# A change to a kernel

A Trainium2 kernel in raw Bass. Each change is traced through the code before it is run; then its result is given, and at the end why.

## The kernel

This version passes the check below. Parts that the changes do not touch are left out, as marked.

~~~python
from collections import namedtuple
from contextlib import ExitStack
import concourse.bass as bass
from concourse import mybir
F32 = mybir.dt.float32
F32R = mybir.dt.float32r
ALU = mybir.AluOpType
ACT = mybir.ActivationFunctionType
AX = mybir.AxisListType
Batch = namedtuple("Batch", "half slot")
def number(b):
    return 2 * b.half + b.slot
def done(b, per=1, k=None):
    return per * number(b) + (per if k is None else k)
def wait(eng, sem, count):
    if not isinstance(count, int) or count > 0:
        eng.wait_ge(sem, count)
def build(nc, x, ctx, Wq, bq, Wk, bk, Wv, bv, Wo, bo, W1, b1, W2, b2,
          ln_q_g, ln_q_b, ln_ff_g, ln_ff_b, gamma, beta, out):
    P = 128
    B, LQ, D = x.shape
    LK = ctx.shape[1]
    FF = W1.shape[1]
    H = 16
    DH = D // H
    QT = LQ // P
    KD = D // P
    PAIRS = H // 2
    NU = FF // (2 * P)
    BANK = 512
    VW = 32
    SQ = 32
    KVW = D + 2
    PARTS = 3
    LN_EPS = 1e-5
    Z_EPS = 1e-6
    SCALE = float(DH) ** -0.5
    assert QT == 2 and KD == 2 and B % 2 == 0 and B >= 10 and QT * D == BANK and SCALE == 0.25
    es = ExitStack()
    with es:
        def sb(name, shape, dt=F32):
            return es.enter_context(nc.sbuf_tensor(name, shape, dt))
        def sem(name):
            return es.enter_context(nc.semaphore(name))
        wq_hi, wq_lo = sb("wq_hi", [P, KD, D], F32R), sb("wq_lo", [P, KD, D], F32R)
        wkv_hi, wkv_lo = sb("wkv_hi", [P, KD, 2 * D], F32R), sb("wkv_lo", [P, KD, 2 * D], F32R)
        wo_hi, wo_lo = sb("wo_hi", [P, KD, D], F32R), sb("wo_lo", [P, KD, D], F32R)
        w1_hi, w1_lo = sb("w1_hi", [P, KD, FF], F32R), sb("w1_lo", [P, KD, FF], F32R)
        w2_hi, w2_lo = sb("w2_hi", [P, FF // P, D], F32R), sb("w2_lo", [P, FF // P, D], F32R)
        cols = sb("cols", [P, 7, KD])
        q_gain = sb("q_gain", [P, KD])
        tilt = sb("tilt", [P, 2, KD])
        q_tilt_wide, ff_tilt_wide = sb("q_tilt_wide", [P, KD, P]), sb("ff_tilt_wide", [P, KD, P])
        q_tilt_row, ff_tilt_row = sb("q_tilt_row", [1, P]), sb("ff_tilt_row", [1, P])
        ones = sb("ones", [P, LQ])
        bv_wide = sb("bv_wide", [P, KD, P])
        bo_all, b2_all = sb("bo_all", [P, D]), sb("b2_all", [P, D])
        gamma_all, beta_all = sb("gamma_all", [P, D]), sb("beta_all", [P, D])
        ident = sb("ident", [P, P])
        minus_half = sb("minus_half", [P, QT])
        xs = sb("xs", [P, 2, QT, D])
        cs = sb("cs", [LK, 2, D])
        x_bo = sb("x_bo", [P, QT, D])
        stats = sb("stats", [P, 3, QT, 6])
        mv = sb("mv", [P, 3, QT, 2])
        var_eps = sb("var_eps", [P, 3, QT])
        rstd = sb("rstd", [P, 3, QT])
        xn = sb("xn", [P, QT, D])
        xT_hi, xT_lo = sb("xT_hi", [P, KD, LQ], F32R), sb("xT_lo", [P, KD, LQ], F32R)
        cT_hi, cT_lo = sb("cT_hi", [P, KD, LK], F32R), sb("cT_lo", [P, KD, LK], F32R)
        q_hi, q_lo = sb("q_hi", [P, KD, LQ], F32R), sb("q_lo", [P, KD, LQ], F32R)
        k_rows = sb("k_rows", [LK, D])
        k_hi, k_lo = sb("k_hi", [P, KD, LK], F32R), sb("k_lo", [P, KD, LK], F32R)
        q_stack = sb("q_stack", [P, 2, PAIRS, LQ], F32R)
        k_stack = sb("k_stack", [P, 2, PAIRS, LK], F32R)
        v_aug = sb("v_aug", [LK, 2, H, VW])
        neg_max = sb("neg_max", [P, H, QT])
        maxT_hi, maxT_lo = sb("maxT_hi", [H * QT, P], F32R), sb("maxT_lo", [H * QT, P], F32R)
        probs_all = sb("probs_all", [P, H, LQ])
        probs = probs_all[0:LK]
        den_inv = sb("den_inv", [P, H // 4, LQ // SQ])
        cnT = sb("cnT", [P, KD, LQ])
        cnT_hi, cnT_lo = sb("cnT_hi", [P, KD, LQ], F32R), sb("cnT_lo", [P, KD, LQ], F32R)
        k_phi = sb("k_phi", [LK, D])
        c_hi, c_lo = sb("c_hi", [LK, 2, KVW], F32R), sb("c_lo", [LK, 2, KVW], F32R)
        kp_hi, kp_lo = sb("kp_hi", [LK, D], F32R), sb("kp_lo", [LK, D], F32R)
        kv_hi, kv_lo = sb("kv_hi", [P, 2, KD, KVW], F32R), sb("kv_lo", [P, 2, KD, KVW], F32R)
        x1, hn = sb("x1", [P, QT, D]), sb("hn", [P, QT, D])
        x1_b2 = sb("x1_b2", [P, 2, QT, D])
        hT_hi, hT_lo = sb("hT_hi", [P, KD, LQ], F32R), sb("hT_lo", [P, KD, LQ], F32R)
        late = sb("late", [P, 2 * BANK + 2 * QT * D])
        th = late[:, 0:2 * BANK].rearrange("p (u n) -> p u n", u=2)
        act_f = sb("act_f", [P, NU, BANK])
        a_hi, a_lo = sb("a_hi", [P, NU, BANK], F32R), sb("a_lo", [P, NU, BANK], F32R)
        x2, q_phi = (late[:, 2 * BANK + i * QT * D:2 * BANK + (i + 1) * QT * D].rearrange("p (t e) -> p t e", t=QT)
                     for i in range(2))
        qpT_hi, qpT_lo = sb("qpT_hi", [P, KD, LQ], F32R), sb("qpT_lo", [P, KD, LQ], F32R)
        z_den, z_inv = sb("z_den", [P, QT]), sb("z_inv", [P, QT])
        x3_tiles = sb("x3_tiles", [P, 4, QT, D])
        x3, y, yg, y_out = (x3_tiles[:, i] for i in range(4))
        mean_rstd, shift = sb("mean_rstd", [P, 3, QT]), sb("shift", [P, 3, QT])
        wq_raw = hn
        cn = hn[:].rearrange("p t (n w) -> p t n w", w=SQ)
        bo_row = probs[0:1].rearrange("o h q -> o (h q)")[:, 0:D]
        b1_row = x1_b2[0:1].rearrange("o s t e -> o (s t e)")
        bq_row = cnT[0:1, 0]
        w1_in = act_f[:].rearrange("p u (i n) -> p (u i n)", i=2).rearrange("p (k n) -> p k n", k=KD)
        w2_in = late[:].rearrange("p (c n) -> p c n", n=D)
        wqkvo_in = x3_tiles[:].rearrange("p i t e -> p (i t e)").rearrange("p (i k n) -> p i k n", i=4, k=KD)
        S = es.enter_context(nc.psum_tensor("S", [P, 4, BANK], F32))
        X = es.enter_context(nc.psum_tensor("X", [P, 4, BANK], F32))
        wq_loaded, wkv_loaded, bq_loaded, bk_loaded, w2_loaded, dense_small_loaded = (
            sem(n) for n in ("wq_loaded", "wkv_loaded", "bq_loaded", "bk_loaded", "w2_loaded", "dense_small_loaded"))
        gain_loaded, wo_w1_loaded, b1_loaded, rows_loaded = sem("gain_loaded"), sem("wo_w1_loaded"), sem("b1_loaded"), sem("rows_loaded")
        passed, ones_set, wq_ordered, fixed_set, ident_set = (
            sem(n) for n in ("passed", "ones_set", "wq_ordered", "fixed_set", "ident_set"))
        k_fixed, a_late = sem("k_fixed"), sem("a_late")
        bq_ps, b1_ps, rows_ps, w_hid, dense_hid, gain_set, proj_set = (
            sem(n) for n in ("bq_ps", "b1_ps", "rows_ps", "w_hid", "dense_hid", "gain_set", "proj_set"))
        q_tilt_set, ff_tilt_set, q_tilt_spread, wq_set, wq_hid, wq_split, w1_set = (
            sem(n) for n in ("q_tilt_set", "ff_tilt_set", "q_tilt_spread", "wq_set", "wq_hid", "wq_split", "w1_set"))
        dense_spread, dense_set = sem("dense_spread"), sem("dense_set")
        x_loaded = [sem(f"x_loaded{i}") for i in range(2)]
        c_loaded = [sem(f"c_loaded{i}") for i in range(2)]
        q_stacked, k_stacked, max_stacked, stored = (sem(n) for n in ("q_stacked", "k_stacked", "max_stacked", "stored"))
        xT_ps, cT_ps, q_ps, k_ps, kv_rows_ps, kv_ps, s_ps, maxT_ps, st_ps, pv_ps = (
            sem(n) for n in ("xT_ps", "cT_ps", "q_ps", "k_ps", "kv_rows_ps", "kv_ps", "s_ps", "maxT_ps", "st_ps", "pv_ps"))
        wo_ps, hT_ps, f1_ps, f2_ps, qpT_ps, la_ps = (
            sem(n) for n in ("wo_ps", "hT_ps", "f1_ps", "f2_ps", "qpT_ps", "la_ps"))
# ... lines 130 to 142 left out
        c_mined, c_hid, c_split, x_bo_set, var1, rstd1, var2, rstd2, x1_b2_set, a_split, x2_mined, var3, rstd3 = (
            sem(n) for n in ("c_mined", "c_hid", "c_split", "x_bo_set", "var1", "rstd1", "var2", "rstd2", "x1_b2_set",
                             "a_split", "x2_mined", "var3", "rstd3"))
        mean1, mean2, mean3, shift1, shift2, shift3 = (
            sem(n) for n in ("mean1", "mean2", "mean3", "shift1", "shift2", "shift3"))
        y_set, yg_set, y_out_set = (sem(n) for n in ("y_set", "yg_set", "y_out_set"))
        BQ_COUNT, BK_COUNT, DENSE_SMALL_COUNT, FIXED_COUNT = 16, 16 * 8, 16 * 4, 3
        block = es.enter_context(nc.Block())
        def periods(eng, period, set_up_projections=None):
            def line(n):
                return [Batch(m // 2, m % 2) if 0 <= m < B else None for m in (n + 1, n, n - 1, n - 2, n - 3, n - 4)]
            for n in range(-1, B + 4):
                period(eng, *line(n))
                if n == -1 and set_up_projections is not None:
                    set_up_projections()
        def raw(w, i):
            return w[:, i * P:(i + 1) * P].rearrange("p (c u e) -> p c e u", c=4, u=2)
        def permuted(w, i):
            return w[:, 0:D].rearrange("p (c e i u) -> p i c e u", c=4, i=2, u=2)[:, i]
        def chunks(w, order):
            return [order(w[:, k], i) for k in range(KD) for i in range(2)]
        def settled(eng):
            eng.sem_inc(passed)
        def is_first(b):
            return isinstance(b.half, int) and b == Batch(0, 0)
        def is_last(b):
            return b is not None and isinstance(b.half, int) and number(b) == B - 1
        def k_bank(f):
            return 2 if is_first(f) else 1
        @block.sync
        def _(sp):
            def load_x(b):
                for sem_ in (x_bo_set, xn_set):
                    wait(sp, sem_, number(b) - 1)
                sp.dma_start(xs[:, b.slot], x[bass.ds(number(b), 1)].rearrange("b (t p) d -> p (b t) d", p=P)
                             ).then_inc(x_loaded[b.slot], 16)
            def load_c(b):
                for sem_ in (cT_ps, k_phi_set, c_split):
                    wait(sp, sem_, number(b) - 1)
                sp.dma_start(cs[:, b.slot], ctx[bass.ds(number(b), 1)].rearrange("b k d -> k (b d)")
                             ).then_inc(c_loaded[b.slot], 16)
            def load_weight(dst, w, sem_):
                sp.dma_start(dst, w.rearrange("(k p) n -> p k n", p=P)).then_inc(sem_, 16)
            def load_columns(i, v, sem_):
                sp.dma_start(cols[:, i], v.rearrange("(k p) -> p k", p=P), allow_slow_non_contiguous=True).then_inc(sem_, 16)
            load_weight(wqkvo_in[:, 0], Wq, wq_loaded)
            load_x(Batch(0, 0))
# ... lines 190 to 193 left out
            load_weight(wqkvo_in[:, 2], Wv, wkv_loaded)
            sp.dma_start(bq_row, bq.rearrange("(a d) -> a d", a=1)).then_inc(bq_loaded, 16)
            load_x(Batch(0, 1))
            load_c(Batch(0, 1))
            load_weight(wqkvo_in[:, 3], Wo, wo_w1_loaded)
            load_weight(w1_in, W1, wo_w1_loaded)
            for i, v in ((2, bv), (5, ln_ff_g), (6, ln_ff_b)):
                load_columns(i, v, dense_small_loaded)
            sp.dma_start(b1_row, b1.rearrange("(a d) -> a d", a=1)).then_inc(b1_loaded, 16)
            sp.dma_start(bo_row, bo.rearrange("(a d) -> a d", a=1)).then_inc(dense_small_loaded, 16)
            load_weight(w2_in, W2, w2_loaded)
            for dst, v in ((b2_all, b2), (gamma_all, gamma), (beta_all, beta)):
                sp.dma_start(dst[:], v.rearrange("(a d) -> a d", a=1).to_broadcast([P, D])).then_inc(rows_loaded, 16)
            def store(d):
                if is_last(d):
                    for t in range(QT):
                        sp.wait_ge(y_out_set, done(d) + t)
                        sp.dma_start(out[number(d), t * P:(t + 1) * P], y_out[:, t]).then_inc(stored, 16)
                    return
                sp.wait_ge(y_out_set, done(d))
                sp.dma_start(out[bass.ds(number(d), 1)].rearrange("b (t p) d -> p (b t) d", p=P), y_out
                             ).then_inc(stored, 16)
            def period(sp, g, f, a, b, d, e):
                def copy_queries():
                    if b is not None:
                        sp.wait_ge(st_ps, done(b, PAIRS))
                        settled(sp)
                    sp.wait_ge(q_split, done(f))
                    for part, src in enumerate((q_hi, q_hi, q_lo)):
                        sp.dma_start(q_stack[32 * part:32 * part + 32, f.slot].bitcast(F32), src[:].bitcast(F32)
                                     ).then_inc(q_stacked, 16)
                def copy_keys():
                    if is_first(f):
                        sp.wait_ge(k_fixed, 9)
                    if a is not None:
                        sp.wait_ge(st_ps, done(a, PAIRS))
                        settled(sp)
                    sp.wait_ge(k_split, done(f))
                    settled(sp)
                    for part, src in enumerate((k_hi, k_lo, k_hi)):
                        for ab in range(2):
                            r = 32 * part + DH * ab
                            sp.dma_start(k_stack[r:r + DH, ab].bitcast(F32), src[64 * ab:64 * ab + 64].bitcast(F32)
                                         ).then_inc(k_stacked, 16)
                new = g is not None and not (isinstance(g.half, int) and g.half == 0)
                if a is not None:
                    for ready, part, src in ((maxT_hid, 0, maxT_hi), (maxT_split, 1, maxT_lo)):
                        sp.wait_ge(ready, done(a))
                        sp.dma_start(q_stack[96 + 2 * part:98 + 2 * part, a.slot].bitcast(F32),
                                     src[:].bitcast(F32)).then_inc(max_stacked, 16)
                if new:
                    load_c(g)
                    load_x(g)
                if f is not None:
                    if not is_first(f):
                        copy_queries()
                    copy_keys()
                if e is not None:
                    store(e)
            periods(sp, period)
            sp.wait_ge(stored, 16 * (B - 1 + QT))
        K_DMAS, Q_DMAS = PARTS * 2, PARTS
        @block.tensor
        def _(pe):
            def split_mm(out_, stat, mov, n):
                parts = [(c, s, m) for c in range(n) for s, m in ((0, 1), (1, 0), (0, 0))]
                for i, (c, s, m) in enumerate(parts):
                    last = nc.tensor.matmul(out_, stat(c, s), mov(c, m), start=(i == 0), stop=(i == len(parts) - 1))
                return last
            pe.wait_ge(ident_set, 2)
            def query_tilt():
                pe.wait_ge(wq_loaded, 16)
                pe.wait_ge(q_tilt_spread, 1)
                pe.wait_ge(bq_loaded, BQ_COUNT)
                for i in range(2):
                    row = permuted(S[:, 3], i).rearrange("p c e u -> p c u e")
                    n = slice(i * P, (i + 1) * P)
                    for k in range(KD):
                        nc.tensor.matmul(row, q_tilt_wide[:, k], wqkvo_in[:, 0, k, n], start=(k == 0), stop=False)
                    last = nc.tensor.matmul(row, q_tilt_row[:], bq_row[:, n], start=False, stop=True)
                last.then_inc(bq_ps, 1)
            def ffn_tilt():
                pe.wait_ge(wo_w1_loaded, 16 * 2)
                pe.wait_ge(b1_loaded, 16)
                pe.wait_ge(dense_spread, 1)
                for i in range(2):
                    n = slice(i * BANK, (i + 1) * BANK)
                    for k in range(KD):
                        nc.tensor.matmul(S[:, i], ff_tilt_wide[:, k], w1_in[:, k, n], start=(k == 0), stop=False)
                    last = nc.tensor.matmul(S[:, i], ff_tilt_row[:], b1_row[:, n], start=False, stop=True)
                last.then_inc(b1_ps, 1)
            def spread_bo(f, k):
                if k == 0:
                    pe.wait_ge(v_copied, done(f))
                    pe.wait_ge(wo_w1_loaded, 16 * 2)
                    pe.wait_ge(dense_small_loaded, DENSE_SMALL_COUNT)
                    pe.wait_ge(dense_spread, 1)
                nc.tensor.matmul(X[:, 2, 0:D], bv_wide[:, k], wqkvo_in[:, 3, k], start=(k == 0), stop=False)
                if k == KD - 1:
                    nc.tensor.matmul(X[:, 2, 0:D], ones[0:1, 0:P], bo_row, start=False, stop=True).then_inc(rows_ps, 1)
            def rows_to_columns(out_, src):
                for k in range(KD):
                    for t in range(QT):
                        last = nc.tensor.transpose(out_[:, k * LQ + t * P:k * LQ + (t + 1) * P],
                                                   src[:, t, k * P:(k + 1) * P], ident[:])
                return last
            def context_columns(f, a, d, e):
# ... lines 301 to 307 left out
                for k in range(KD):
                    last = nc.tensor.transpose(X[:, 0, k * LK:(k + 1) * LK], cs[:, f.slot, k * P:(k + 1) * P],
                                               ident[0:LK, 0:LK])
                last.then_inc(cT_ps, 1)
            def q_phi_columns(e, a):
                pe.wait_ge(q_phi_set, done(e, QT))
                if a is not None:
                    pe.wait_ge(q_split, done(a))
                rows_to_columns(X[:, 1], q_phi).then_inc(qpT_ps, 1)
            def last_q_phi_columns(e, t):
                pe.wait_ge(q_phi_set, done(e, QT, t + 1))
                for k in range(KD):
                    last = nc.tensor.transpose(X[:, 1 + t, k * P:(k + 1) * P], q_phi[:, t, k * P:(k + 1) * P], ident[:])
                last.then_inc(qpT_ps, 1)
            def project_kv(f, a, b):
                pe.wait_ge(cT_split, done(f))
                if b is not None:
                    pe.wait_ge(att_set, done(b, 2))
                elif a is not None:
                    pe.wait_ge(v_copied, done(a))
                split_mm(X[0:LK, 3, 0:2 * D], lambda c, s: (cT_hi, cT_lo)[s][:, c],
                         lambda c, m: (wkv_hi, wkv_lo)[m][:, c], KD).then_inc(kv_rows_ps, 1)
            def linear_attention(e, b, tiles=range(QT)):
                pe.wait_ge(qpT_split, done(e) + (tiles[0] if is_last(e) else 0))
                pe.wait_ge(kv_split, done(e, KD))
                if b is not None:
                    pe.wait_ge(probs_set, done(b, PAIRS))
                else:
                    pe.wait_ge(x3_set, number(e))
                for t in tiles:
                    split_mm(S[:, 2 + t, 0:KVW], lambda c, s: (qpT_hi, qpT_lo)[s][:, c, t * P:(t + 1) * P],
                             lambda c, m: (kv_hi, kv_lo)[m][:, e.slot, c], KD).then_inc(la_ps, 1)
            def ffn_up(d, b, f, u, i):
# ... lines 341 to 350 left out
                if u >= 2 and i == 0:
                    pe.wait_ge(act_set, done(d, NU, u - 1))
                m = 2 * u + i
                o = X[:, 2 + u % 2, i * LQ:(i + 1) * LQ]
                parts = [(c, s, v) for c in range(KD) for s, v in ((0, 1), (1, 0), (0, 0))]
                for n, (c, s, v) in enumerate(parts):
                    last = nc.tensor.matmul(o, (w1_hi, w1_lo)[s][:, c, m * P:(m + 1) * P], (hT_hi, hT_lo)[v][:, c],
                                            start=(n == 0), stop=(n == len(parts) - 1))
                if i == 1:
                    last.then_inc(f1_ps, 1)
            def scores(a, b, e, t, half):
                if t == 0 and half == 0:
                    pe.wait_ge(k_stacked, 16 * K_DMAS * done(a))
                    pe.wait_ge(q_stacked, 16 * Q_DMAS * done(a))
                    if b is not None:
                        pe.wait_ge(cn_set, done(b))
                if t == 0 and half == 1 and e is not None:
                    pe.wait_ge(x3_set, done(e))
                if t > 0:
                    pe.wait_ge(max_set, done(a, 2 * QT, 2 * (t - 1) + half + 1))
                for p in range(half * PAIRS // 2, (half + 1) * PAIRS // 2):
                    last = nc.tensor.matmul(S[:, p // 2, (p % 2) * LQ:(p % 2) * LQ + 2 * LK],
                                            q_stack[0:96, a.slot, p, t * P:(t + 1) * P],
                                            k_stack[0:96, :, p], start=True, stop=True)
                last.then_inc(s_ps, 1)
            def k_columns(f, a, e):
                pe.wait_ge(k_copied, done(f))
                if e is not None:
                    pe.wait_ge(qpT_split, done(e))
                elif a is not None:
                    pe.wait_ge(q_split, done(a))
                for g in range(KD):
                    last = nc.tensor.transpose(X[:, k_bank(f), g * LK:(g + 1) * LK], k_rows[:, g * P:(g + 1) * P], ident[0:LK, 0:LK])
                last.then_inc(k_ps, 1)
            def project_o(b, f, e):
                pe.wait_ge(cnT_split, done(b))
                if f is not None:
                    pe.wait_ge(cT_split, done(f))
                elif e is not None:
                    pe.wait_ge(x2_set, done(e, QT))
                for t in range(QT):
                    last = split_mm(X[:, 0, t * D:(t + 1) * D], lambda c, s: (cnT_hi, cnT_lo)[s][:, c, t * P:(t + 1) * P],
                                    lambda c, m: (wo_hi, wo_lo)[m][:, c], KD)
                last.then_inc(wo_ps, 1)
            def max_columns(a):
                pe.wait_ge(max_set, done(a, 2 * QT))
                last = nc.tensor.transpose(S[0:H * QT, 0, 0:P], neg_max[:].rearrange("p h t -> p (h t)"), ident[:])
                last.then_inc(maxT_ps, 1)
            def x_columns(f):
                pe.wait_ge(xn_set, done(f))
                if not is_first(f):
                    pe.wait_ge(k_split, done(f))
                rows_to_columns(X[:, 1], xn).then_inc(xT_ps, 1)
            def project_q(f):
                pe.wait_ge(xT_split, done(f))
                for g in range(KD):
                    last = split_mm(X[:, 1, g * LQ:(g + 1) * LQ],
                                    lambda c, s: (wq_hi, wq_lo)[s][:, c, g * P:(g + 1) * P],
                                    lambda c, m: (xT_hi, xT_lo)[m][:, c], KD)
                last.then_inc(q_ps, 1)
            def hidden_columns(b, a):
                pe.wait_ge(hn_set, done(b))
                if a is not None:
                    pe.wait_ge(max_set, done(a, 2 * QT, 2 * QT - 1))
                rows_to_columns(S[:, 1], hn).then_inc(hT_ps, 1)
            def linear_state(b, d, f):
                pe.wait_ge(kp_split, done(b))
                pe.wait_ge(c_split, done(b))
                if d is not None:
                    pe.wait_ge(act_set, done(d, NU))
                elif f is not None:
                    pe.wait_ge(v_copied, done(f))
                for c in range(KD):
                    split_mm(X[:, 2 + c, 0:KVW], lambda _, s: (kp_hi, kp_lo)[s][:, c * P:(c + 1) * P],
                             lambda _, m: (c_hi, c_lo)[m][:, b.slot], 1).then_inc(kv_ps, 1)
            def ffn_down(d, b, e, u, t):
# ... lines 427 to 429 left out
                    pe.wait_ge(x2_set, done(e, QT))
                if t == 0 and is_last(d) and u >= 2:
                    pe.wait_ge(a_late, u - 1)
                elif t == 0:
                    pe.wait_ge(a_split, done(d, NU, u + 1))
                for i in range(2):
                    for s, v in ((0, 1), (1, 0), (0, 0)):
                        lo = i * LQ + t * P
                        last = nc.tensor.matmul(X[:, 0, t * D:(t + 1) * D], (a_hi, a_lo)[s][:, u, lo:lo + P],
                                                (w2_hi, w2_lo)[v][:, 2 * u + i],
                                                start=(u == 0 and t == 0 and i == 0 and (s, v) == (0, 1)),
                                                stop=(u == NU - 1 and t == QT - 1 and i == 1 and (s, v) == (0, 0)))
                if u == NU - 1 and t == QT - 1:
                    last.then_inc(f2_ps, 1)
            def scores_T(a, b, p):
                if p == 0:
                    pe.wait_ge(max_stacked, 16 * 2 * done(a))
                    pe.wait_ge(maxT_split, done(a))
                    if b is not None:
                        pe.wait_ge(hT_split, done(b))
                if p >= 4:
                    pe.wait_ge(probs_set, done(a, PAIRS, p - 3))
                for ab in range(2):
                    last = nc.tensor.matmul(S[0:LK, p % 4, ab * LQ:(ab + 1) * LQ], k_stack[0:100, ab, p],
                                            q_stack[0:100, a.slot, p], start=True, stop=True)
                last.then_inc(st_ps, 1)
            def attend(a, b, f, G):
                pe.wait_ge(probs_set, done(a, PAIRS, 2 * G + 2))
                if G == 0:
                    pe.wait_ge(v_copied, done(a))
                    if b is not None:
                        pe.wait_ge(kv_split, done(b, KD))
                    elif f is not None:
                        pe.wait_ge(v_copied, done(f))
                        if is_first(a):
                            pe.wait_ge(dense_set, 1)
                for c in range(4):
                    h = 4 * G + c
                    last = nc.tensor.matmul(X[32 * c:32 * c + VW, 2 + G // 2, (G % 2) * LQ:(G % 2 + 1) * LQ],
                                            v_aug[:, a.slot, h], probs[:, h], start=True, stop=True)
                if G % 2 == 1:
                    last.then_inc(pv_ps, 1)
            def period(pe, g, f, a, b, d, e):
                def up(u, halves=range(2)):
                    if d is not None:
                        for i in halves:
                            ffn_up(d, b, f, u, i)
                def down(u, tiles=range(QT)):
                    if d is not None:
                        for t in tiles:
                            ffn_down(d, b, e, u, t)
# ... lines 481 to 568 left out
        def _(act):
            def columns_hi(dst, bank):
                return nc.scalar.copy(dst[:], X[:, bank].rearrange("p (k q) -> p k q", k=KD))
            def wo_high():
                act.wait_ge(wo_w1_loaded, 16 * 2)
                nc.scalar.copy(wo_hi[:], wqkvo_in[:, 3]).then_inc(dense_hid, 1)
            def w2_high():
                act.wait_ge(w2_loaded, 16)
                nc.scalar.activation(w2_hi[:], w2_in, ACT.Identity, scale=0.5).then_inc(dense_hid, 1)
            def w1_high():
                act.wait_ge(w1_set, 1)
                for k in range(KD):
                    nc.scalar.copy(w1_hi[:, k], w1_in[:, k]).then_inc(dense_hid, 1)
            def period(act, g, f, a, b, d, e):
                def exp_x2(e, t):
                    act.wait_ge(x2_mined, done(e, QT, t + 1))
                    nc.scalar.activation(q_phi[:, t], q_phi[:, t], ACT.Exp).then_inc(x2_exped, 1)
                def hidden_hi(u):
                    if d is not None:
                        act.wait_ge(act_set, done(d, NU, u + 1))
                        if u == 0:
                            wait(act, f2_ps, number(d))
                        nc.scalar.copy(a_hi[:, u], act_f[:, u]).then_inc(a_hid, 1)
                def gate(u):
                    if d is not None:
                        act.wait_ge(f1_ps, done(d, NU, u + 1))
                        wait(act, act_set, NU * number(d) + u - 1)
                        nc.scalar.activation(th[:, u % 2], X[:, 2 + u % 2], ACT.Tanh, scale=0.5).then_inc(th_set, 1)
                def normalise(i, dst, src):
                    for t in range(QT):
                        last = nc.scalar.activation(dst[:, t], src[:, t], ACT.Identity, bias=shift[:, i, t:t + 1],
                                                    scale=rstd[:, i, t:t + 1])
                    return last
# ... lines 602 to 614 left out
                if f is not None:
                    act.wait_ge(cT_ps, done(f))
                    wait(act, kv_rows_ps, number(f))
                    nc.scalar.copy(cT_hi[:], X[:, 0, 0:KD * LK].rearrange("p (k q) -> p k q", k=KD)).then_inc(cT_hid, 1)
                if is_last(d):
                    gate(0)
# ... lines 621 to 625 left out
                def x_high():
                    act.wait_ge(xT_ps, done(f))
                    wait(act, q_ps, number(f))
                    columns_hi(xT_hi, 1).then_inc(xT_hid, 1)
                def normalise_x():
                    act.wait_ge(shift1, done(f))
                    wait(act, xT_ps, number(f))
                    normalise(0, xn, xs[:, f.slot]).then_inc(xn_set, 1)
                if f is not None:
# ... lines 635 to 640 left out
                    wait(act, k_ps, number(f))
                    nc.scalar.copy(k_rows[:], X[0:LK, 3, 0:D]).then_inc(k_copied, 1)
                    wait(act, pv_ps, 2 * (number(f) - 1))
                    for i in range(2):
                        last = nc.scalar.copy(
                            v_aug[:, f.slot].rearrange("k (i u c) w -> k i c u w", i=2, u=2)[:, i, :, :, 0:DH],
                            X[0:LK, 3, D + i * P:D + (i + 1) * P].rearrange("k (c u e) -> k c u e", c=4, u=2))
                    last.then_inc(v_copied, 1)
                if b is not None:
# ... lines 650 to 654 left out
                if f is not None:
# ... lines 656 to 659 left out
                    for g_ in range(KD):
                        nc.scalar.activation(k_hi[:, g_], X[:, k_bank(f), g_ * LK:(g_ + 1) * LK], ACT.Identity,
                                             bias=cols[:, 1, g_:g_ + 1]).then_inc(k_hid, 1)
                if f is not None and not is_first(f):
# ... lines 664 to 695 left out
                if f is not None:
# ... lines 697 to 699 left out
                    if is_first(f):
                        act.wait_ge(q_split, done(f))
                        for part, src in enumerate((q_hi, q_hi, q_lo)):
                            act.dma_start(q_stack[32 * part:32 * part + 32, f.slot].bitcast(F32), src[:].bitcast(F32)
                                          ).then_inc(q_stacked, 16)
                        wo_high()
# ... lines 706 to 710 left out
                if a is not None:
                    if is_first(a):
                        act.wait_ge(dense_set, 1)
                    wait(act, pv_ps, 2 * number(a))
                    for p in range(PAIRS):
                        if p == PAIRS - 1 and d is not None:
                            exp_x2(d, 0)
                        act.wait_ge(st_ps, done(a, PAIRS, p + 1))
                        nc.scalar.activation(probs[:, 2 * p:2 * p + 2], S[0:LK, p % 4].rearrange("k (h q) -> k h q", h=2),
                                             ACT.Exp).then_inc(probs_set, 1)
            for j in range(4):
                for g in range(KD):
                    act.dma_start(cols[j:P:4, 1, g:g + 1],
                                  bk.rearrange("(i g a u e o) -> i u g a e o", i=2, g=2, a=2, u=2, o=1)[j // 2, j % 2, g],
                                  allow_slow_non_contiguous=True).then_inc(bk_loaded, 16)
            act.wait_ge(wkv_loaded, 16 * 2)
            for dst, src in zip(chunks(wkv_hi, permuted), chunks(wqkvo_in[:, 1], raw)):
                last = nc.scalar.copy(dst, src)
            last.then_inc(w_hid, 1)
            nc.scalar.copy(wkv_hi[:, :, D:2 * D], wqkvo_in[:, 2]).then_inc(w_hid, 1)
            act.wait_ge(fixed_set, FIXED_COUNT)
            periods(act, period)
        @block.vector
        def _(dve):
            V = nc.vector
            V.memset(ones[:], 1.0)
            V.memset(q_tilt_row[:], SCALE / D)
            V.memset(ff_tilt_row[:], 1.0 / D).then_inc(ones_set, 1)
            def set_up_projections():
                dve.wait_ge(wkv_loaded, 16 * 2)
                dve.wait_ge(w_hid, 1)
                for dst, src, hi in zip(chunks(wkv_lo, permuted), chunks(wqkvo_in[:, 1], raw), chunks(wkv_hi, permuted)):
                    V.tensor_tensor(dst, src, hi.bitcast(F32), ALU.subtract)
                dve.wait_ge(w_hid, 2)
                V.tensor_tensor(wkv_lo[:, :, D:2 * D], wqkvo_in[:, 2], wkv_hi[:, :, D:2 * D].bitcast(F32),
                                ALU.subtract).then_inc(proj_set, 1)
            def set_up_query():
                dve.wait_ge(bq_ps, 1)
                dve.wait_ge(wq_ordered, 1)
                dve.wait_ge(gain_set, 1)
                for k in range(KD):
                    last = V.scalar_tensor_tensor(out=wq_raw[:, k], in0=wq_raw[:, k], scalar=q_gain[:, k:k + 1],
                                                  in1=S[:, 3, 0:D], op0=ALU.mult, op1=ALU.add)
                last.then_inc(wq_set, 1)
            def query_low():
                dve.wait_ge(wq_set, 1)
                dve.wait_ge(wq_hid, 1)
                V.tensor_tensor(wq_lo[:], wq_raw[:], wq_hi[:].bitcast(F32), ALU.subtract).then_inc(wq_split, 1)
            def spread_dense():
                dve.wait_ge(dense_small_loaded, DENSE_SMALL_COUNT)
                V.tensor_tensor(tilt[:, 1], cols[:, 6], cols[:, 5], ALU.subtract).then_inc(ff_tilt_set, 1)
                for k in range(KD):
                    V.tensor_scalar(bv_wide[:, k], ones[:, 0:P], cols[:, 2, k:k + 1], None, ALU.mult)
                dve.wait_ge(ff_tilt_set, 1)
                for k in range(KD):
                    last = V.tensor_scalar(ff_tilt_wide[:, k], ones[:, 0:P], tilt[:, 1, k:k + 1], 1.0 / D, ALU.mult, ALU.mult)
                last.then_inc(dense_spread, 1)
            def wo_low():
                dve.wait_ge(dense_hid, 1)
                V.tensor_tensor(wo_lo[:], wqkvo_in[:, 3], wo_hi[:].bitcast(F32), ALU.subtract)
            def w2_low():
                dve.wait_ge(dense_hid, 2)
                V.scalar_tensor_tensor(out=w2_lo[:], in0=w2_in, scalar=0.5, in1=w2_hi[:].bitcast(F32), op0=ALU.mult,
                                       op1=ALU.subtract)
            def w1_tilted():
                dve.wait_ge(b1_ps, 1)
                for k in range(KD):
                    last = V.scalar_tensor_tensor(out=w1_in[:, k], in0=w1_in[:, k], scalar=cols[:, 5, k:k + 1],
                                                  in1=S[:, 0:2].rearrange("p b n -> p (b n)"), op0=ALU.mult, op1=ALU.add)
                last.then_inc(w1_set, 1)
            def w1_low():
                dve.wait_ge(w1_set, 1)
                for k in range(KD):
                    dve.wait_ge(dense_hid, 3 + k)
                    V.tensor_tensor(w1_lo[:, k], w1_in[:, k], w1_hi[:, k].bitcast(F32), ALU.subtract)
            def dense_rows():
                dve.wait_ge(rows_ps, 1)
                V.tensor_copy(bo_all[:], X[:, 2, 0:D]).then_inc(dense_set, 1)
            def row_stats(i, src, stat_sem):
                for t in range(QT):
                    last = V.bn_stats(stats[:, i, t], src[:, t])
                last.then_inc(stat_sem, 1)
            def mean_variance(i, stat_sem, mv_sem, b):
                dve.wait_ge(stat_sem, done(b))
                settled(dve)
                for t in range(QT):
                    last = V.bn_aggr(mv[:, i, t], stats[:, i, t])
                last.then_inc(mv_sem, 1)
            def lo_part(dst, src, hi):
                return V.tensor_tensor(dst, src, hi.bitcast(F32), ALU.subtract)
            def bank(b):
                return X[:, b].rearrange("p (k q) -> p k q", k=KD)
            def flat(tile):
                return tile[:].rearrange("p t e -> p (t e)")
            def maxima(a, t, half):
                dve.wait_ge(s_ps, done(a, 2 * QT, 2 * t + half + 1))
                if t == 0 and half == 0:
                    wait(dve, maxT_ps, number(a))
                pairs = slice(half * PAIRS // 2, (half + 1) * PAIRS // 2)
                V.tensor_reduce(neg_max[:, :, t].rearrange("p (a m) -> p m a", a=2)[:, pairs],
                                S[:].rearrange("p b n -> p (b n)").rearrange("p (m n) -> p m n", n=LQ)[:, pairs, 0:2 * LK]
                                .rearrange("p m (a k) -> p m a k", a=2),
                                axis=AX.X, op=ALU.max, negate=True).then_inc(max_set, 1)
            def hidden(d, u):
                dve.wait_ge(th_set, done(d, NU, u + 1))
                wait(dve, a_split, NU * number(d))
                V.scalar_tensor_tensor(out=act_f[:, u], in0=th[:, u % 2], scalar=1.0, in1=X[:, 2 + u % 2],
                                       op0=ALU.add, op1=ALU.mult).then_inc(act_set, 1)
            def last_hidden_lo(d, u):
                dve.wait_ge(a_hid, done(d, NU, u + 1))
                if u == 0:
                    dve.wait_ge(f2_ps, number(d))
                lo_part(a_lo[:, u], act_f[:, u], a_hi[:, u]).then_inc(a_split, 1)
            def residual_out(e):
                dve.wait_ge(la_ps, done(e, QT))
                V.tensor_scalar(z_den[:], S[:, 2:4, D], Z_EPS, None, ALU.add).then_inc(z_set, 1)
                dve.wait_ge(z_set, done(e))
                V.reciprocal(z_inv[:], z_den[:]).then_inc(z_inved, 1)
                dve.wait_ge(z_inved, done(e))
                wait(dve, y_set, number(e))
                for t in range(QT):
                    last = V.scalar_tensor_tensor(out=x3[:, t], in0=S[:, 2 + t, 0:D], scalar=z_inv[:, t:t + 1],
                                                  in1=x2[:, t], op0=ALU.mult, op1=ALU.add)
                last.then_inc(x3_set, 1)
            def attention_rows(b, i):
                dve.wait_ge(pv_ps, done(b, 2, i + 1))
                dve.wait_ge(probs_set, done(b, PAIRS, 5 + i))
                V.transpose(S[:, i], X[:, 2 + i]).then_inc(att_set, 1)
            def denominators(b):
                dve.wait_ge(att_set, done(b, 2))
                att = S[:, 0:2].rearrange("p i n -> p (i n)").rearrange("p (g w) -> p g w", w=SQ)
                V.reciprocal(den_inv[:].rearrange("p g n -> p (g n)"), att[:, :, DH]).then_inc(den_set, 1)
            def attention_out(b):
                dve.wait_ge(den_set, done(b))
                wait(dve, hT_ps, number(b))
                for i in range(KD):
                    att = S[:, i].rearrange("p (u n w) -> p n u w", u=2, w=SQ)
                    last = V.tensor_tensor(cn[:, i].rearrange("p n (u e) -> p n u e", u=2), att[:, :, :, 0:DH],
                                           den_inv[:, 2 * i:2 * i + 2].rearrange("p u n -> p n u")[:, :, :, None]
                                           .to_broadcast([P, LQ // SQ, 2, DH]), ALU.mult)
                last.then_inc(cn_set, 1)
                dve.wait_ge(cn_set, done(b))
# ... lines 853 to 902 left out
            def last_scaled(e, t):
                dve.wait_ge(rstd3, done(e) + t)
                dve.wait_ge(yg_set, done(e) + t)
                wait(dve, stored, 16 * number(e))
                V.scalar_tensor_tensor(out=y_out[:, t], in0=yg[:, t], scalar=rstd[:, 2, t:t + 1], in1=beta_all[:],
                                       op0=ALU.mult, op1=ALU.add).then_inc(y_out_set, 1)
            def period(dve, g, f, a, b, d, e):
# ... lines 910 to 916 left out
                def x_low():
                    dve.wait_ge(xT_hid, done(f))
                    lo_part(xT_lo[:], bank(1), xT_hi[:]).then_inc(xT_split, 1)
# ... lines 920 to 924 left out
                if f is not None:
                    dve.wait_ge(cT_hid, done(f))
                    lo_part(cT_lo[:], X[:, 0, 0:KD * LK].rearrange("p (k q) -> p k q", k=KD), cT_hi[:]).then_inc(cT_split, 1)
                    if is_first(f):
                        set_up_query()
# ... lines 930 to 960 left out
                if f is not None:
# ... lines 962 to 964 left out
                    for c in range(KD):
                        last = V.scalar_tensor_tensor(out=k_lo[:, c], in0=X[:, k_bank(f), c * LK:(c + 1) * LK],
                                                      scalar=cols[:, 1, c:c + 1], in1=k_hi[:, c].bitcast(F32), op0=ALU.add,
                                                      op1=ALU.subtract)
# ... lines 969 to 1040 left out
            dve.wait_ge(q_tilt_set, 1)
            for k in range(KD):
                last = V.tensor_scalar(q_tilt_wide[:, k], ones[:, 0:P], tilt[:, 0, k:k + 1], SCALE / D, ALU.mult, ALU.mult)
            last.then_inc(q_tilt_spread, 1)
            dve.wait_ge(wq_loaded, 16)
            for dst, src in zip(chunks(wq_raw, permuted), chunks(wqkvo_in[:, 0], raw)):
                last = V.tensor_copy(dst, src)
            last.then_inc(wq_ordered, 1)
            periods(dve, period, set_up_projections)
        @block.gpsimd
        def _(pool):
            G = nc.gpsimd
            G.memset(ident[:], 0.0).then_inc(ident_set, 1)
            pool.wait_ge(ident_set, 1)
            G.affine_select(out=ident[:], in_=ident[:], compare_op=ALU.not_equal, fill=1.0, base=0,
                            pattern=[[-1, P]], channel_multiplier=1).then_inc(ident_set, 1)
            G.memset(minus_half[:], -0.5)
            G.memset(v_aug[:], 0.0).then_inc(fixed_set, 1)
            pool.wait_ge(fixed_set, 1)
            G.memset(v_aug[:, :, :, DH:DH + 1], 1.0).then_inc(fixed_set, 1)
            G.memset(c_hi[:, :, D:D + 1].bitcast(F32), 1.0)
            G.memset(c_hi[:, :, D + 1:KVW].bitcast(F32), 0.0)
            G.memset(c_lo[:, :, D:KVW].bitcast(F32), 0.0).then_inc(fixed_set, 1)
            def scale_and_shift(i, mv_sem, var_sem, rstd_sem, mean_sem, shift_sem, used, b, centre):
                pool.wait_ge(mv_sem, done(b))
                settled(pool)
                G.tensor_scalar(var_eps[:, i], mv[:, i, :, 1], 1.0, LN_EPS, ALU.mult, ALU.add).then_inc(var_sem, 1)
                pool.wait_ge(var_sem, done(b))
                wait(pool, used, number(b))
                G.tensor_tensor(rstd[:, i], var_eps[:, i], minus_half[:], ALU.pow).then_inc(rstd_sem, 1)
                pool.wait_ge(rstd_sem, done(b))
                G.tensor_tensor(mean_rstd[:, i], mv[:, i, :, 0], rstd[:, i], ALU.mult).then_inc(mean_sem, 1)
                pool.wait_ge(mean_sem, done(b))
                settled(pool)
                G.tensor_scalar(shift[:, i], mean_rstd[:, i], -1.0, centre, ALU.mult, ALU.add).then_inc(shift_sem, 1)
            def finish(d):
                scale_and_shift(2, mv3, var3, rstd3, mean3, shift3, y_set, d, 0.0)
                pool.wait_ge(shift3, done(d))
                settled(pool)
                for t in range(QT):
                    last = G.tensor_scalar(y[:, t], x3[:, t], rstd[:, 2, t:t + 1], shift[:, 2, t:t + 1],
                                           ALU.mult, ALU.add)
                last.then_inc(y_set, 1)
                pool.wait_ge(y_set, done(d))
                for t in range(QT):
                    last = G.tensor_tensor(yg[:, t], y[:, t], gamma_all[:], ALU.mult)
                last.then_inc(yg_set, 1)
                pool.wait_ge(yg_set, done(d))
                wait(pool, stored, 16 * number(d))
                for t in range(QT):
                    last = G.tensor_tensor(y_out[:, t], yg[:, t], beta_all[:], ALU.add)
                last.then_inc(y_out_set, 1)
            def period(pool, g, f, a, b, d, e):
# ... lines 1094 to 1102 left out
                def hidden_lo(u):
                    if d is not None and not is_last(d):
                        pool.wait_ge(a_hid, done(d, NU, u + 1))
                        if u == 0:
                            wait(pool, f2_ps, number(d))
                        G.tensor_tensor(a_lo[:, u], act_f[:, u], a_hi[:, u].bitcast(F32), ALU.subtract).then_inc(a_split, 1)
# ... lines 1109 to 1130 left out
                    if is_first(a):
                        pool.wait_ge(dense_set, 1)
                    pool.wait_ge(x_loaded[a.slot], 16 * (a.half + 1))
                    wait(pool, x1_set, number(a))
                    for t in range(QT):
                        last = G.tensor_tensor(x_bo[:, t], xs[:, a.slot, t], bo_all[:], ALU.add)
                    last.then_inc(x_bo_set, 1)
                hidden_lo(2)
                hidden_lo(3)
                if b is not None:
                    if is_first(b):
                        pool.wait_ge(rows_loaded, 16 * 3)
                    pool.wait_ge(x1_set, done(b))
                    wait(pool, x2_set, QT * (number(b) - 1))
                    for t in range(QT):
                        last = G.tensor_tensor(x1_b2[:, b.slot, t], x1[:, t], b2_all[:], ALU.add)
                    last.then_inc(x1_b2_set, 1)
                if g is not None:
                    scale_and_shift(0, mv1, var1, rstd1, mean1, shift1, xn_set, g, 1.0)
                if e is not None:
                    finish(e)
            def fill_key_rows():
                pool.wait_ge(fixed_set, FIXED_COUNT)
                G.memset(k_stack[:].bitcast(F32), 0.0).then_inc(k_fixed, 1)
                for n, rows_ in enumerate((4, 3, 2, 1)):
                    pool.wait_ge(k_fixed, 1 + 2 * n)
                    for ab in range(2):
                        G.memset(k_stack[96:96 + rows_, ab].bitcast(F32), float((n + ab) % 2)).then_inc(k_fixed, 1)
                pool.wait_ge(k_fixed, 9)
            periods(pool, period, fill_key_rows)
_INS = ['x', 'ctx_1024', 'L0_xattn_Wq', 'L0_xattn_bq', 'L0_xattn_Wk', 'L0_xattn_bk', 'L0_xattn_Wv', 'L0_xattn_bv',
        'L0_xattn_Wo', 'L0_xattn_bo', 'L0_xattn_W1', 'L0_xattn_b1', 'L0_xattn_W2', 'L0_xattn_b2', 'L0_xattn_ln_q_g',
        'L0_xattn_ln_q_b', 'L0_xattn_ln_ff_g', 'L0_xattn_ln_ff_b', 'L1_xattn_gamma', 'L1_xattn_beta']
def kernel(**inputs):
    import numpy as _np
    import concourse.bacc as _bacc
    from concourse import mybir as _mybir
    from concourse.bass_utils import run_bass_kernel_spmd as _run
    nc = _bacc.Bacc("TRN2", target_bir_lowering=False, num_devices=1)
    arrays, args = {}, []
    for name in _INS:
        a = _np.ascontiguousarray(inputs[name])
        arrays[f"in_{name}_dram"] = a
        args.append(nc.dram_tensor(f"in_{name}_dram", a.shape, _mybir.dt.from_np(a.dtype), kind="ExternalInput").ap())
    args.append(nc.dram_tensor("out_0_dram", inputs["x"].shape, _mybir.dt.float32, kind="ExternalOutput").ap())
    build(nc, *args)
    r = _run(nc, [arrays], core_ids=[0])
    return r.results[0]["out_0_dram"]
~~~

## The check

Each version is built for the chip and then run in the instruction-level simulator with its race detector on. The run must end, and the outputs must be finite and agree with the reference within bounds. A version can fail by a data race, a semaphore race, a deadlock, NaN or inf, wrong values, a read of memory that it has not written, or a refusal by the build. The simulator fills memory that was never written with NaN and refuses most reads of bytes that still belong to an earlier tile.

## Change 1, to the kernel above

~~~diff
--- before.py
+++ after.py
@@ -50,10 +50,7 @@
         cols = sb("cols", [P, 7, KD])
         q_gain = sb("q_gain", [P, KD])
         tilt = sb("tilt", [P, 2, KD])
-        q_tilt_wide, ff_tilt_wide = sb("q_tilt_wide", [P, KD, P]), sb("ff_tilt_wide", [P, KD, P])
         q_tilt_row, ff_tilt_row = sb("q_tilt_row", [1, P]), sb("ff_tilt_row", [1, P])
-        ones = sb("ones", [P, LQ])
-        bv_wide = sb("bv_wide", [P, KD, P])
         bo_all, b2_all = sb("bo_all", [P, D]), sb("b2_all", [P, D])
         gamma_all, beta_all = sb("gamma_all", [P, D]), sb("beta_all", [P, D])
         ident = sb("ident", [P, P])
@@ -72,7 +69,7 @@
         k_rows = sb("k_rows", [LK, D])
         k_hi, k_lo = sb("k_hi", [P, KD, LK], F32R), sb("k_lo", [P, KD, LK], F32R)
         q_stack = sb("q_stack", [P, 2, PAIRS, LQ], F32R)
-        k_stack = sb("k_stack", [P, 2, PAIRS, LK], F32R)
+        k_stack = sb("k_stack", [P, 2, 2, PAIRS, LK], F32R)
         v_aug = sb("v_aug", [LK, 2, H, VW])
         neg_max = sb("neg_max", [P, H, QT])
         maxT_hi, maxT_lo = sb("maxT_hi", [H * QT, P], F32R), sb("maxT_lo", [H * QT, P], F32R)
@@ -100,6 +97,8 @@
         x3, y, yg, y_out = (x3_tiles[:, i] for i in range(4))
         mean_rstd, shift = sb("mean_rstd", [P, 3, QT]), sb("shift", [P, 3, QT])
         wq_raw = hn
+        q_tilt_wide, ff_tilt_wide, bv_wide = (probs_all[:, 1 + i].rearrange("p (k n) -> p k n", k=KD) for i in range(3))
+        ones = probs_all[:, 4]
         cn = hn[:].rearrange("p t (n w) -> p t n w", w=SQ)
         bo_row = probs[0:1].rearrange("o h q -> o (h q)")[:, 0:D]
         b1_row = x1_b2[0:1].rearrange("o s t e -> o (s t e)")
@@ -223,17 +222,17 @@
                         sp.dma_start(q_stack[32 * part:32 * part + 32, f.slot].bitcast(F32), src[:].bitcast(F32)
                                      ).then_inc(q_stacked, 16)
                 def copy_keys():
-                    if is_first(f):
-                        sp.wait_ge(k_fixed, 9)
-                    if a is not None:
-                        sp.wait_ge(st_ps, done(a, PAIRS))
+                    if number(f) < 2:
+                        sp.wait_ge(k_fixed, 8 * done(f))
+                    if b is not None:
+                        sp.wait_ge(st_ps, done(b, PAIRS))
                         settled(sp)
                     sp.wait_ge(k_split, done(f))
                     settled(sp)
                     for part, src in enumerate((k_hi, k_lo, k_hi)):
                         for ab in range(2):
                             r = 32 * part + DH * ab
-                            sp.dma_start(k_stack[r:r + DH, ab].bitcast(F32), src[64 * ab:64 * ab + 64].bitcast(F32)
+                            sp.dma_start(k_stack[r:r + DH, f.slot, ab].bitcast(F32), src[64 * ab:64 * ab + 64].bitcast(F32)
                                          ).then_inc(k_stacked, 16)
                 new = g is not None and not (isinstance(g.half, int) and g.half == 0)
                 if a is not None:
@@ -245,9 +244,9 @@
                     load_c(g)
                     load_x(g)
                 if f is not None:
+                    copy_keys()
                     if not is_first(f):
                         copy_queries()
-                    copy_keys()
                 if e is not None:
                     store(e)
             periods(sp, period)
@@ -371,7 +370,7 @@
                 for p in range(half * PAIRS // 2, (half + 1) * PAIRS // 2):
                     last = nc.tensor.matmul(S[:, p // 2, (p % 2) * LQ:(p % 2) * LQ + 2 * LK],
                                             q_stack[0:96, a.slot, p, t * P:(t + 1) * P],
-                                            k_stack[0:96, :, p], start=True, stop=True)
+                                            k_stack[0:96, a.slot, :, p], start=True, stop=True)
                 last.then_inc(s_ps, 1)
             def k_columns(f, a, e):
                 pe.wait_ge(k_copied, done(f))
@@ -450,7 +449,7 @@
                 if p >= 4:
                     pe.wait_ge(probs_set, done(a, PAIRS, p - 3))
                 for ab in range(2):
-                    last = nc.tensor.matmul(S[0:LK, p % 4, ab * LQ:(ab + 1) * LQ], k_stack[0:100, ab, p],
+                    last = nc.tensor.matmul(S[0:LK, p % 4, ab * LQ:(ab + 1) * LQ], k_stack[0:100, a.slot, ab, p],
                                             q_stack[0:100, a.slot, p], start=True, stop=True)
                 last.then_inc(st_ps, 1)
             def attend(a, b, f, G):
@@ -1151,12 +1150,13 @@
                     finish(e)
             def fill_key_rows():
                 pool.wait_ge(fixed_set, FIXED_COUNT)
-                G.memset(k_stack[:].bitcast(F32), 0.0).then_inc(k_fixed, 1)
-                for n, rows_ in enumerate((4, 3, 2, 1)):
-                    pool.wait_ge(k_fixed, 1 + 2 * n)
-                    for ab in range(2):
-                        G.memset(k_stack[96:96 + rows_, ab].bitcast(F32), float((n + ab) % 2)).then_inc(k_fixed, 1)
-                pool.wait_ge(k_fixed, 9)
+                pool.wait_ge(shift1, 1)
+                for slot in range(2):
+                    for n, rows_ in enumerate((4, 3, 2, 1)):
+                        wait(pool, k_fixed, 8 * slot + 2 * n)
+                        for ab in range(2):
+                            G.memset(k_stack[96:96 + rows_, slot, ab].bitcast(F32), float((n + ab) % 2)).then_inc(k_fixed, 1)
+                pool.wait_ge(k_fixed, 16)
             periods(pool, period, fill_key_rows)
 _INS = ['x', 'ctx_1024', 'L0_xattn_Wq', 'L0_xattn_bq', 'L0_xattn_Wk', 'L0_xattn_bk', 'L0_xattn_Wv', 'L0_xattn_bv',
         'L0_xattn_Wo', 'L0_xattn_bo', 'L0_xattn_W1', 'L0_xattn_b1', 'L0_xattn_W2', 'L0_xattn_b2', 'L0_xattn_ln_q_g',
~~~

### Trace

1. The diff, hunk by hunk.
 - Own allocations for `q_tilt_wide`, `ff_tilt_wide`, `ones` and `bv_wide` are deleted.
 - `k_stack` grows from `[P, 2, PAIRS, LK]` to `[P, 2, 2, PAIRS, LK]`, with the slot first and then `ab`.
 - The four deleted names become views of `probs_all[:, 1]` to `probs_all[:, 4]`.
 - `copy_keys` (sync) waits on `k_fixed` for `8 * done(f)` in the first two batches and on `st_ps` for `b` instead of `a`. It writes `k_stack[r:r + DH, f.slot, ab]`.
 - `copy_keys()` moves ahead of `copy_queries()`.
 - `scores` and `scores_T` read `k_stack` at `a.slot`.
 - `fill_key_rows` (gpsimd) loses `G.memset(k_stack[:].bitcast(F32), 0.0)`, gains `pool.wait_ge(shift1, 1)`, and loops over two slots with 16 increments of `k_fixed`.

2. Space. The assertions give KD = 2, so D = 256, LQ = 256, PAIRS = 8 and DH = 16. The four removed buffers held 4 * 1024 = 4096 bytes per partition. `k_stack` adds 2 * 8 * LK * 4 = 64 * LK bytes. LK is a shape from the inputs and is not printed. At LK = 64 the growth is nil, and at LK = 128 it is 4096 bytes net. The total cannot be fixed without LK, so no refusal follows from the printed lines.

3. Views in `probs_all`. Each `probs_all[:, 1 + i]` is `[P, 256]` and splits into k = 2, n = 128, which matches the old `[P, KD, P]`. `ones` is `[P, 256]` as before. `bo_row` takes the first 256 elements of partition 0, that is h = 0, while the views occupy h = 1 to 4. They are disjoint.

4. Does `probs` overwrite the views while they are in use? The first exponentials of batch 0 sit behind `act.wait_ge(dense_set, 1)`. `dense_set` comes from `dense_rows` after `dve.wait_ge(rows_ps, 1)`, and `rows_ps` comes from the last matmul of `spread_bo`, the one reading `ones[0:1, 0:P]` and `bo_row`. PE matmuls complete in program order, so the earlier `bv_wide` reads are finished as well. `q_tilt_wide` is read before `bq_ps`, on which `set_up_query` waits in batch 0, so batch 0's queries depend on it. The place of `ffn_tilt` in the PE `period` is left out. Its own wait on `dense_spread` orders the writer before the read, and the exponentials also wait for `st_ps`, a later PE increment if `ffn_tilt` is issued earlier. No conflict is visible.

5. Does the new wait in `fill_key_rows` hang? `periods` calls `period` for n = -1 with g = Batch(0, 0) and only then the set-up function. In that period gpsimd runs `scale_and_shift(0, ..., shift1, xn_set, g, 1.0)`, which takes `shift1` to 1. `pool.wait_ge(shift1, 1)` is therefore met by the pool's own earlier work, fed by vector statistics of batch 0. It closes.

6. Counts of `k_fixed`. Slot 0: n = 0 waits for 0 (skipped), then two increments give 2; n = 1 waits for 2, n = 2 for 4, n = 3 for 6, ending at 8. Slot 1 waits for 8, 10, 12 and 14, ending at 16. Sync waits for 8 at f = 0 and 16 at f = 1, from the same single producer. From f = 2 on no wait is needed because the first two were already passed. The counts agree.

7. Slot reuse. In period n, f = n, a = n - 1 and b = n - 2. f = 2 writes slot 0, last read by batch 0 = b, in `scores` and `scores_T`. `sp.wait_ge(st_ps, done(b, PAIRS))` waits for 8, batch 0's last transposed score. For f = 9, b = 7 and the wait is for 64. PE completes in order, so `scores` of b is covered too. The readers moved to `a.slot` consistently. No overwrite hazard appears.

8. `k_stacked` is now raised for f while a may still be waited for by PE at `96 * done(a)`. Those DMAs follow `k_split` of f, and `k_hi`/`k_lo` can be rewritten only once the earlier copies have read them. The waits before those writes lie in left-out `period` lines, so a mixed count is neither shown nor excluded here.

9. Which rows of `k_stack` are written now? For ab = 0, `r = 32 * part + DH * ab` gives r = 0, 32, 64, and each DMA covers 16 partitions: 0-15, 32-47 and 64-79. For ab = 1 r = 16, 48, 80: partitions 16-31, 48-63 and 80-95. A size check agrees: 64 source partitions * 2 * LK equals 16 * 8 * LK. The fill writes `k_stack[96:96 + rows_, slot, ab]`, rows 96 to 99 only.

10. Who writes rows 16-31, 48-63 and 80-95 at ab = 0, and rows 0-15, 32-47 and 64-79 at ab = 1? In the old code it was `G.memset(k_stack[:].bitcast(F32), 0.0)`, which made the other head's half zero. That line is gone and no hunk adds another. The hunk offsets stay at -1 from the `copy_keys` hunks to the last, so nothing is inserted in between. The q views were not moved onto `k_stack`, and it aliases nothing else printed.

11. Are those rows read? `scores` uses `k_stack[0:96, a.slot, :, p]`, both `ab` values over all 96 partitions, and `scores_T` uses `k_stack[0:100, a.slot, ab, p]`. `q_stack[32 * part:32 * part + 32]` carries two heads, 16 rows each, so the contraction needs zero in the other head's rows. With a = Batch(0, 0), the first `scores` matmul at t = 0, p = 0 streams rows 16-31 at ab = 0. Its waits on `k_stacked` and `q_stacked` cover only the copied rows. Those bytes were never written, and the simulator holds NaN there. Both slots are affected, and no schedule avoids it.

12. Consequence if the read were let through: NaN times a real query value stays NaN in the accumulated score, so `maxima` and the exponentials would take it in as well.

13. Weighing. The unproven matters are the space total and the left-out waits around `k_stacked`. The certain fault is the missing zero fill, met at the first `scores` matmul of batch 0. The forecast is a failure at a read of never-written SBUF. The same fault could be named by its NaN, but the read comes first.

Verdict before the run: it reads memory that it has not written, or goes out of bounds (chance of passing: 4 in 100).

### Result

The version read memory that it had not written, or went out of bounds.

~~~text
RuntimeError: Attempt to read data for sbuf tensor k_stack (id: 45) accessed memory that's partially uninitialized
~~~

## Trying a fix

Steps 10 and 11 found this: the message's `k_stack` is the tensor whose unfilled rows 16-31, 48-63 and 80-95 at ab = 0, and their complement at ab = 1, `scores` reads. The `id: 45` is the simulator's own label. The zero fill must return, ordered before the copies.

~~~diff
--- before.py
+++ after.py
@@ -224,5 +224,5 @@
                 def copy_keys():
                     if number(f) < 2:
-                        sp.wait_ge(k_fixed, 8 * done(f))
+                        sp.wait_ge(k_fixed, 1 + 8 * done(f))
                     if b is not None:
                         sp.wait_ge(st_ps, done(b, PAIRS))
@@ -1152,10 +1152,11 @@
                 pool.wait_ge(fixed_set, FIXED_COUNT)
                 pool.wait_ge(shift1, 1)
+                G.memset(k_stack[:].bitcast(F32), 0.0).then_inc(k_fixed, 1)
                 for slot in range(2):
                     for n, rows_ in enumerate((4, 3, 2, 1)):
-                        wait(pool, k_fixed, 8 * slot + 2 * n)
+                        wait(pool, k_fixed, 1 + 8 * slot + 2 * n)
                         for ab in range(2):
                             G.memset(k_stack[96:96 + rows_, slot, ab].bitcast(F32), float((n + ab) % 2)).then_inc(k_fixed, 1)
-                pool.wait_ge(k_fixed, 16)
+                pool.wait_ge(k_fixed, 17)
             periods(pool, period, fill_key_rows)
 _INS = ['x', 'ctx_1024', 'L0_xattn_Wq', 'L0_xattn_bq', 'L0_xattn_Wk', 'L0_xattn_bk', 'L0_xattn_Wv', 'L0_xattn_bv',
~~~

One zero fill covers both slots and both heads and adds one increment. Slot 0 then ends at 9 and slot 1 at 17, the counts sync awaits before its first copies. The early `k_stacked` increments follow the wait on `maxT_hid` of batch a, hence the score wait they could disturb. The remaining risk is a second fault behind the first, in the views of `probs_all` or in the left-out waits; it is modest. Chance of passing: 87 in 100.

The patched version passed the check.

The pass confirms the missing zeros and the counts 9 and 17 together; the patched version was not run on a chip. It cures the fault and keeps the second slot, the views and the earlier key copies. The full memset overlaps rows 96 to 99, so the first row fills must follow it; the patch gives up only the change's dropping of that memset. The forecast's order through `maxT_hid` rests on its producer in left-out lines.

## Why change 1 failed

The rule that decides is that never-written memory may as a rule not be read; it comes from the check and the message. Before the change the full memset, waited for through `k_fixed`, protected these rows. Its zeros are operands, since each 32-row block of `q_stack` holds two heads and zero rows cancel the other one. On a chip (not run) the matmul `lhsT.T @ rhs` would add whatever those rows held times real queries, so the scores would be wrong unless the rows happened to hold zeros.

The trace in hindsight. The forecast was right. Steps 9 to 11 decided it, and they hold. The recount gives 48 unwritten rows among 0-95 per `ab` and slot, `k_fixed` at 8 and 16 before the fix, and 64 * LK bytes of growth against 4096 removed. Step 4 in part and step 8 rested on left-out lines. The run reached simulation, which settles the space doubt of step 2. The patched version keeps the views in `probs_all` and the shared count of `k_stacked`, so those doubts of steps 4 and 8 raised nothing in the simulator; a chip was not run. For step 8, sync waits on `maxT_hid` of a before it copies the keys of f, which likely orders those increments after the `scores` wait on a's count. Step 12's spread of NaN was not reached.

To carry over. When a change removes a memset of a buffer, list the bytes that the remaining DMAs and memsets write before each read, in every slot and block, and compare them with the full range that the readers take in, here the partitions that the matmuls contract over.
